# A change to a kernel

A Trainium2 kernel in raw Bass. Each change is traced through the code before it is run; then its result is given, and at the end why.

## The inputs

From the reference program:

~~~python
kernel_name = 'mk_macaron_d1_jaxref_r4_137a34'
_drawn_inputs = setup_inputs
def setup_inputs(seed: int=0):
    np.random.seed(seed)
    _w = jnp.asarray
    def _L0_attn_setup():
        import jax, jax.numpy as jnp
        import numpy as np
        B, N, C = (4, 1370, 256)
        H, DH = (16, C // 16)
        N_ROPE = 1369
        def _rotate_half(x):
            x1, x2 = jnp.split(x, 2, axis=-1)
            return jnp.concatenate([-x2, x1], axis=-1)
        def _rope_apply(x, sin, cos):
            return x * cos + _rotate_half(x) * sin
        key = jax.random.key(seed)
        ks = jax.random.split(key, 7)
        return {'x': jax.random.normal(ks[0], (B, N, C), dtype=jnp.float32), 'sin': jax.random.normal(ks[1], (N_ROPE, DH), dtype=jnp.float32), 'cos': jax.random.normal(ks[2], (N_ROPE, DH), dtype=jnp.float32), 'w_qkv': jax.random.normal(ks[3], (C, 3 * C), dtype=jnp.float32) * C ** (-0.5), 'b_qkv': jax.random.normal(ks[4], (3 * C,), dtype=jnp.float32) * 0.02, 'w_proj': jax.random.normal(ks[5], (C, C), dtype=jnp.float32) * C ** (-0.5), 'b_proj': jax.random.normal(ks[6], (C,), dtype=jnp.float32) * 0.02}
    _L0_attn_in = _L0_attn_setup()
    def _L0_ffn_setup():
        import jax, jax.numpy as jnp
        import numpy as np
        B, T, D, F_FF, E, TOP_K = (8, 512, 256, 1024, 8, 2)
        CAP_FACTOR = 1.25
        key = jax.random.key(seed)
        ks = jax.random.split(key, 7)
        s = 0.02
        return {'x': jax.random.normal(ks[0], (B, T, D), dtype=jnp.float32), 'w_router': jax.random.normal(ks[1], (D, E), dtype=jnp.float32) * s, 'b_router': jnp.zeros((E,), dtype=jnp.float32), 'w1': jax.random.normal(ks[2], (E, D, F_FF), dtype=jnp.float32) * s, 'b1': jnp.zeros((E, F_FF), dtype=jnp.float32), 'w2': jax.random.normal(ks[3], (E, F_FF, D), dtype=jnp.float32) * s, 'b2': jnp.zeros((E, D), dtype=jnp.float32)}
    _L0_ffn_in = _L0_ffn_setup()
    _d = {'L0_attn_x': _L0_attn_in['x'], 'L0_attn_sin': _L0_attn_in['sin'], 'L0_attn_cos': _L0_attn_in['cos'], 'L0_attn_w_qkv': _L0_attn_in['w_qkv'], 'L0_attn_b_qkv': _L0_attn_in['b_qkv'], 'L0_attn_w_proj': _L0_attn_in['w_proj'], 'L0_attn_b_proj': _L0_attn_in['b_proj'], 'L0_ffn_w_router': _L0_ffn_in['w_router'], 'L0_ffn_b_router': _L0_ffn_in['b_router'], 'L0_ffn_w1': _L0_ffn_in['w1'], 'L0_ffn_b1': _L0_ffn_in['b1'], 'L0_ffn_w2': _L0_ffn_in['w2'], 'L0_ffn_b2': _L0_ffn_in['b2']}
    _x0 = _d['L0_attn_x']
    _d['L0_attn_x'] = jax.random.normal(jax.random.fold_in(jax.random.key(seed), 1), (2, 2048, 256), dtype=_x0.dtype)
    del _x0
    return _d
def setup_inputs(seed=0):
    import zlib
    import numpy as np
    out = dict(_drawn_inputs(seed))
    spreads = {'L0_ffn_b_router': (0.0, 0.1), 'L0_ffn_b1': (0.0, 0.318), 'L0_ffn_b2': (0.0, 0.1)}
    factors = {}
    for name, (base, spread) in spreads.items():
        noise = np.random.default_rng([zlib.crc32(name.encode()), seed]).standard_normal(out[name].shape)
        drawn = base * np.exp(spread * noise) if base else spread * noise
        out[name] = jnp.asarray(drawn.astype(out[name].dtype))
    for name, factor in factors.items():
        out[name] = (out[name] * factor).astype(out[name].dtype)
    return out
~~~

## The kernel

This version passes the check below. Parts that the changes do not touch are left out, as marked.

~~~python
from contextlib import ExitStack
import concourse.bass as bass
from concourse import mybir
F32, F32R, BF16, I32 = mybir.dt.float32, mybir.dt.float32r, mybir.dt.bfloat16, mybir.dt.int32
ALU = mybir.AluOpType
ACT = mybir.ActivationFunctionType
AX = mybir.AxisListType
P = 128
B, T, D = 2, 2048, 256
N = B * T
KD = D // P
H, DH = 16, 16
HALF = DH // 2
N_ROPE = 1369
PREFIX = T - N_ROPE
# ... lines 16 to 18 left out
SLOT_TILES = CAP // P
TILES = N // P
CHUNK = 512
CT = CHUNK // P
NCH = N // CHUNK
BCH = T // CHUNK
# ... lines 25 to 27 left out
NH = B * H
KT = T // P
PARTS = 3
# ... lines 31 to 34 left out
FT = 4
HT = P // DH
HH = CAP // 2
def wait(eng, sem, value):
    if not isinstance(value, int) or value > 0:
        eng.wait_ge(sem, value)
def hold(eng, sem, value, passed):
    if not isinstance(value, int) or value > 0:
        eng.wait_ge(sem, value)
        eng.sem_inc(passed, 1)
# ... lines 45 to 48 left out
        self.eng, self.sem, self.base, self.n = eng, sem, 0, 0
    def add(self, ins):
        ins.then_inc(self.sem, 1)
        self.n += 1
# ... lines 53 to 58 left out
def pair_loop(eng, steps, head, body, pairs):
    head()
    at = steps.n if steps else 0
    body(0, False)
    per = steps.n - at if steps else 0
    with eng.Fori(1, pairs - 1) as i:
        if steps:
            steps.restart(i * per + at)
        body(i, False)
    if steps:
        steps.restart((pairs - 1) * per + at)
    body(pairs - 1, True)
def build(nc, x, sin, cos, w_qkv, b_qkv, w_proj, b_proj, w_router, b_router, w1, b1, w2, b2, out):
    ctx = ExitStack()
    def sem(name):
        return ctx.enter_context(nc.semaphore(name))
    def pair(name):
        return [sem(f"{name}{q}") for q in range(2)]
    def sb(scope, name, shape, dt=F32):
        return scope.enter_context(nc.sbuf_tensor(name, shape, dt))
    def ps(scope, name, shape, dt=F32):
        return scope.enter_context(nc.psum_tensor(name, shape, dt))
# ... lines 81 to 83 left out
    max_rows = nc.dram_tensor("max_rows", [2, P, PARTS * 32], BF16).ap()
    attn = nc.dram_tensor("attn", [NH * 32, T], F32).ap()
    rden = nc.dram_tensor("rden", [NH, T], F32).ap()
    with ctx:
# ... lines 88 to 93 left out
        before = sb(ctx, "before", [P, P], BF16)
# ... lines 95 to 100 left out
        wqk = sb(ctx, "wqk", [P, KD, FT * P])
        wv = sb(ctx, "wv", [P, KD, D])
        wp = sb(ctx, "wp", [P, KD, D])
        bqk = sb(ctx, "bqk", [P, FT])
# ... lines 105 to 107 left out
        cosT = sb(ctx, "cosT", [P, T])
        sinT = sb(ctx, "sinT", [P, T])
# ... lines 110 to 112 left out
        passed = [sem(f"passed_{e}") for e in ("dve", "pool", "sp")]
# ... lines 114 to 176 left out
        def prepare(scope):
            wq_nat = sb(scope, "wq_nat", [P, KD, 3 * D])
            tab = sb(scope, "tab", [P, 2, KT, DH])
# ... lines 180 to 185 left out
            def sync(sp):
                sp.dma_start(wq_nat[:], w_qkv.rearrange("(k p) f -> p k f", p=P)).then_inc(small_loaded, 16)
                sp.dma_start(wp[:], w_proj.rearrange("(k p) f -> p k f", p=P)).then_inc(small_loaded, 16)
                sp.dma_start(bv[:], b_qkv[:, 2 * D:3 * D].to_broadcast([P, D])).then_inc(small_loaded, 16)
                sp.dma_start(bp[:], b_proj.to_broadcast([P, D])).then_inc(small_loaded, 16)
                for f in range(FT):
                    for s in range(2):
                        src = b_qkv[0, f * P:(f + 1) * P].rearrange("(h s d) -> s h d", h=HT, s=2)[s]
                        sp.dma_start(bqk[s * 64:(s + 1) * 64, f:f + 1], src).then_inc(small_loaded, 16)
                sp.wait_ge(tab_set, 1)
                t0, p0 = PREFIX // P, PREFIX % P
                for n, src in enumerate((cos, sin)):
                    sp.dma_start(tab[p0:P, n, t0, :], src[0:P - p0, :]).then_inc(tab_loaded, 16)
                    sp.dma_start(tab[:, n, t0 + 1:KT, :],
                                 src[P - p0:N_ROPE, :].rearrange("(t p) d -> p t d", p=P)).then_inc(tab_loaded, 16)
            def gpsimd(pool):
                nc.gpsimd.memset(tab[:, 0], 1.0)
                nc.gpsimd.memset(tab[:, 1], 0.0).then_inc(tab_set, 1)
                pool.wait_ge(small_loaded, 16 * SMALL)
                for k in range(KD):
                    for f in range(FT):
                        dst = wqk[:, k, f * P:(f + 1) * P].rearrange("p (s h d) -> p s h d", s=2, h=HT)
                        src = wq_nat[:, k, f * P:(f + 1) * P].rearrange("p (h s d) -> p s h d", h=HT, s=2)
                        nc.gpsimd.tensor_copy(dst, src)
                nc.gpsimd.tensor_copy(wv[:], wq_nat[:, :, 2 * D:3 * D]).then_inc(weights_made, 1)
                pool.wait_ge(weights_made, 1)
            def vector(dve):
                dve.wait_ge(tab_loaded, 64)
                for g in range(8):
                    n, t0 = g // 4, 4 * (g % 4)
# ... lines 216 to 225 stand in the diff
                    pe.wait_ge(wide_made, g + 1)
                    if g >= 2:
                        pe.wait_ge(tab_written, g - 1)
                    for j in range(4):
                        last = nc.tensor.transpose(prep.banks[g % 2][:, j * P:(j + 1) * P], wide[:, g % 2, j, :], ident[:])
                    last.then_inc(wide_turned, 1)
            def scalar(act):
                for g in range(8):
                    act.wait_ge(wide_turned, g + 1)
                    dst = (cosT, sinT)[g // 4][:, (g % 4) * CHUNK:(g % 4 + 1) * CHUNK]
                    nc.scalar.activation(dst, prep.banks[g % 2], ACT.Copy).then_inc(tab_written, 1)
# ... lines 237 to 257 left out
        def norm_stats(nb, steps, c, q):
            for j in range(CT):
                ins = nc.vector.bn_stats(nb.st[q][:, j, :], nb.x[:, bass.ds(c * CT + j, 1), :].rearrange("p a d -> p (a d)"))
            steps.add(ins)
            steps.settle_alone(passed[0])
            for j in range(CT):
                ins = nc.vector.bn_aggr(nb.mv[q][:, j, :], nb.st[q][:, j, :])
            ins.then_inc(nb.stats, 1)
        def norm_rstd(pool, nb, c, q):
            hold(pool, nb.stats, c + 1, passed[1])
            nc.gpsimd.tensor_scalar(nb.ve[q][:], nb.mv[q][:, :, 1], EPS, None, ALU.add).then_inc(nb.ve_made, 1)
            pool.wait_ge(nb.ve_made, c + 1)
            nc.gpsimd.tensor_tensor(out=nb.rs[q][:], in0=nb.ve[q][:], in1=mhalf[:], op=ALU.pow).then_inc(nb.rstd, 1)
        def norm_apply(dve, nb, c, q):
            wait(dve, nb.turned, c - 1)
            dve.wait_ge(nb.stats, c + 1)
            dve.wait_ge(nb.rstd, c + 1)
            for j in range(CT):
                ins = nc.vector.tensor_scalar(nb.xn[q][:, j, :], nb.x[:, bass.ds(c * CT + j, 1), :].rearrange("p a d -> p (a d)"),
                                              nb.mv[q][:, j, 0:1], nb.rs[q][:, j:j + 1], ALU.subtract, ALU.mult)
            ins.then_inc(nb.normed, 1)
        def norm_turn(pe, nb, c, q):
            pe.wait_ge(nb.normed, c + 1)
            wait(pe, nb.xT_ready, c)
            for k in range(KD):
                for j in range(CT):
                    ins = nc.tensor.transpose(nb.pT[:, k, j * P:(j + 1) * P], nb.xn[q][:, j, k * P:(k + 1) * P], ident[:])
            ins.then_inc(nb.turned, 1)
# ... lines 286 to 295 stand in the diff
                rows = [sb(scope, f"rows{tag}{q}", [P, 2, CT, ROW]) for q in range(2)]
                lg = [sb(scope, f"lg{tag}{q}", [P, CT, NE]) for q in range(2)]
                l2 = [sb(scope, f"l2{tag}{q}", [P, CT, NE]) for q in range(2)]
# ... lines 299 to 313 left out
                gate = sb(scope, f"gate{tag}", [P, 2, CT])
                gsum = sb(scope, f"gsum{tag}", [P, 2, CT])
                dest = [sb(scope, f"dest{tag}{q}", [P, 2, CT], I32) for q in range(2)]
# ... lines 317 to 337 stand in the diff
                def _(sp):
                    if not project:
                        def load(c, q, n):
                            wait(sp, x_loaded[q], 16 * n)
                            sp.dma_start(XR[:, bass.ds(c * CT, CT), :],
                                         x[bass.ds(c * CHUNK, CHUNK), :].rearrange("(t p) d -> p t d", p=P)).then_inc(x_loaded[q], 16)
                        load(0, 0, 0)
                        load(1, 1, 0)
                        start.sync(sp)
                        with sp.Fori(1, NCH // 2) as i:
                            for q in range(2):
                                load(2 * i + q, q, i)
                        quarter = N // 4
                        for g in range(4):
                            sp.wait_ge(routed, 3 + g)
                            if g % 2 == 0:
                                load_weights(sp, g // 2, g // 2)
                            sp.dma_start(resid[m][g * quarter:(g + 1) * quarter, :],
# ... lines 356 to 377 stand in the diff
                        store(q)
                    sp.wait_ge(den_inv, 1)
                    sp.dma_start(reciprocals(1), den[:]).then_inc(rden_stored, 16)
                    sp.wait_ge(rden_stored, 16)
                    with sp.Fori(2, NCH // 2) as i:
                        for q in range(2):
                            load(i, q)
                            store(2 * i + q - 2)
                    for c in (NCH - 2, NCH - 1):
                        store(c)
                @block.tensor
                def _(pe):
                    def attend(c, q):
                        pe.wait_ge(o_made, c + 1)
                        wait(pe, x_ready, c)
                        for j in range(CT):
# ... lines 394 to 400 stand in the diff
                        for j in range(CT):
                            for k in range(KD):
                                ins = nc.tensor.matmul(pL[q][:, j, :], nb.xT[q][:, k, j * P:(j + 1) * P], wr[:, k, :],
                                                       start=(k == 0), stop=(k == KD - 1))
                        ins.then_inc(logits, 1)
# ... lines 406 to 413 left out
                    def head():
                        if project:
                            attend(0, 0)
                            attend(1, 1)
                        else:
                            start.tensor(pe)
                        norm_turn(pe, nb, 0, 0)
                        score(0, 0)
# ... lines 422 to 433 left out
                def _(act):
                    def evacuate(c, q):
                        wait(act, logits, c - 1)
                        norm_evacuate(act, nb, c, q)
                    def body(i, last):
                        for q in range(2):
# ... lines 440 to 446 left out
                            nc.scalar.activation(rows[q][:, :, :, 0:D], nb.xn[q][:].unsqueeze(1).to_broadcast([P, 2, CT, D]),
                                                 ACT.Copy).then_inc(row_copied, 1)
                    def head():
                        if not project:
                            start.scalar(act)
                        evacuate(0, 0)
                    pair_loop(act, None, head, body, NCH // 2)
                @block.gpsimd
                def _(pool):
# ... lines 456 to 468 left out
                    def head():
                        if not project:
                            start.gpsimd(pool)
                        norm_rstd(pool, nb, 0, 0)
                        norm_rstd(pool, nb, 1, 1)
                        pool.wait_ge(slots_ready, 16 * NE * (m + 1))
                    pair_loop(pool, None, head, body, NCH // 2)
                    for q in range(2):
                        pool.wait_ge(scattered[q], 128 * (NCH // 2))
                    pool.wait_ge(spare_ready, 32)
                @block.vector
                def _(dve):
# ... lines 481 to 494 stand in the diff
                        hold(dve, x_ready, c + 1, passed[0])
                    def bc(ap):
                        return ap.unsqueeze(2).to_broadcast([P, CT, NE])
                    def choose(c, q):
                        dve.wait_ge(logits, c + 1)
                        steps.add(nc.vector.tensor_tensor(out=lg[q][:], in0=pL[q],
                                                          in1=br[:].unsqueeze(1).to_broadcast([P, CT, NE]), op=ALU.add))
# ... lines 502 to 519 left out
                        nc.vector.tensor_tensor(out=less[q][:, :, NE], in0=top[q][:, 1, :], in1=top[q][:, 0, :],
                                                op=ALU.subtract).then_inc(less_made, 1)
                    def place(c, q, n):
# ... lines 523 to 545 left out
                        wait(dve, scattered[q], 128 * n)
# ... lines 547 to 555 left out
                        nc.vector.tensor_tensor(out=rows[q][:, :, :, D], in0=gate[:],
                                                in1=gsum[:, 1, :].unsqueeze(1).to_broadcast([P, 2, CT]),
                                                op=ALU.mult).then_inc(routed, 1)
                    def normalise(c, q):
                        wait(dve, row_copied, c - 1)
                        norm_apply(dve, nb, c, q)
                    def head():
                        steps.add(nc.vector.memset(seen[0][:], 0.0))
                        steps.add(nc.vector.memset(seen_b[0][:], 0.0))
# ... lines 565 to 574 stand in the diff
                    def body(i, last):
                        for q in range(2):
                            c = 2 * i + q
                            if project and not last:
                                divide(c + 2, q, i + 1)
                            if not (last and q):
# ... lines 581 to 590 left out
        def experts(m):
            tag = f"e{m}"
            with ExitStack() as scope:
                prep = prepare(scope) if m == 0 else None
                XE = [sb(scope, f"XE{tag}{q}", [P, SLOT_TILES, ROW]) for q in range(2)]
                XT = [sb(scope, f"XT{tag}{p}", [P, KD, CAP], F32R) for p in ("hi", "lo")]
                W1s = [sb(scope, f"W1s{tag}{p}", [P, KD, FF], F32R) for p in ("hi", "lo")]
                W2s = [sb(scope, f"W2s{tag}{p}", [P, KF, D], F32R) for p in ("hi", "lo")]
                hid = [sb(scope, f"hid{tag}{p}", [P, KF, CAP], F32R) for p in ("hi", "lo")]
# ... lines 600 to 610 left out
                o_made, o_out, y_made = sem(f"o_made{tag}"), sem(f"o_out{tag}"), sem(f"y_made{tag}")
# ... lines 612 to 618 left out
                NG = len(GROUPS)
# ... lines 620 to 641 left out
                def _(pe):
                    def turn(e, q, n, g0, g1):
                        pe.wait_ge(x_in[q], 16 * (n + 1))
                        for g in range(g0, g1):
                            a, b = GROUPS[g]
                            wait(pe, x_out, NG * e + g - 1)
                            for j in range(a, b):
                                for k in range(KD):
                                    ins = nc.tensor.transpose(pX[:, (NG * q + g) % 2, k, (j - a) * P:(j - a + 1) * P],
# ... lines 651 to 714 left out
                def _(dve):
                    def evacuate(e, q):
                        for g, (a, b) in enumerate(GROUPS):
                            dve.wait_ge(x_turned, NG * e + g + 1)
                            wait(dve, h_made, KF * e)
                            src = pX[:, (NG * q + g) % 2, :, 0:(b - a) * P]
                            high = XT[0][:, :, a * P:b * P]
                            nc.vector.tensor_copy(high, src).then_inc(xt_hi, 1)
                            dve.wait_ge(xt_hi, NG * e + g + 1)
                            nc.vector.tensor_tensor(out=XT[1][:, :, a * P:b * P], in0=src, in1=high, op=ALU.subtract).then_inc(x_out, 1)
# ... lines 725 to 742 left out
                    def head():
                        low1(0, 0)
                        evacuate(0, 0)
# ... lines 746 to 761 left out
                def _(pool):
# ... lines 763 to 765 left out
                    def low2(e, q):
                        pool.wait_ge(w2_hi, e + 1)
                        nc.gpsimd.tensor_tensor(out=W2s[1][:], in0=W2[q][:], in1=W2s[0][:], op=ALU.subtract).then_inc(w2_lo, 1)
                    def body(i, last):
                        for q in range(2):
                            e = 2 * i + q
                            low2(e, q)
                            wait(pool, added, 16 * SLOT_TILES * e)
# ... lines 774 to 780 left out
        def load_parts(sp, n, dq, dk, sm):
            for s in range(2):
                at = 0
                for part, copies in ((0, 3), (1, 2), (2, 1)):
# ... lines 785 to 789 left out
                    sp.dma_start(dq[rows, :], qs.unsqueeze(0).to_broadcast([copies, HALF, T])).then_inc(sm, 16)
                    sp.dma_start(dk[rows, :], ks[0]).then_inc(sm, 16)
                    at += copies
        def qkv(VA, XR, mq0, mk0, m_loaded):
            with ExitStack() as scope:
                nb = norm_buffers(scope, "q", XR)
                RING = 4
                LAG = 2
                ta = [sb(scope, f"ta{r}", [P, CHUNK]) for r in range(2)]
# ... lines 799 to 805 stand in the diff
                x_loaded = pair("x_loadedq")
# ... lines 807 to 815 stand in the diff
                        wait(sp, x_loaded[q], 16 * n)
                        sp.dma_start(XR[:, bass.ds(c * CT, CT), :],
                                     resid[0][bass.ds(c * CHUNK, CHUNK), :].rearrange("(t p) d -> p t d", p=P)).then_inc(x_loaded[q], 16)
                    for q in range(2):
                        load(q, q, 0)
                    with sp.Fori(1, NCH // 2) as i:
                        for q in range(2):
                            load(2 * i + q, q, i)
                    def store(i, k0, k1):
                        for k in range(k0, k1):
                            q, f = divmod(k, FT)
                            sp.wait_ge(low, ITEMS * i + k + 1)
                            sp.wait_ge(mid, ITEMS * i + k + 1)
# ... lines 829 to 843 stand in the diff
                        norm_turn(pe, nb, c, q)
                    def body(i, last):
                        for q in range(2):
                            c = 2 * i + q
                            pe.wait_ge(nb.xT_ready, c + 1)
                            for f in range(FT):
# ... lines 850 to 855 stand in the diff
                                ins.then_inc(q_made, 1)
                                if f not in (1, 2):
                                    continue
                                g = f - 1
                                wait(pe, v_out, 2 * c + g - 1)
                                for j in range(2):
                                    for k in range(KD):
                                        t = 2 * g + j
                                        ins = nc.tensor.matmul(pV[:, g, j, :], nb.xT[q][:, k, t * P:(t + 1) * P], wv[:, k, :],
                                                               start=(k == 0), stop=(k == KD - 1))
                                ins.then_inc(v_made, 1)
                    pair_loop(pe, None, lambda: turn(0, 0), body, NCH // 2)
                @block.scalar
                def _(act):
# ... lines 870 to 915 stand in the diff
                def _(dve):
                    steps = Steps(dve, steps_sem)
# ... lines 918 to 944 stand in the diff
                            q, f = divmod(k, FT)
                            c = 2 * i + q
# ... lines 947 to 968 stand in the diff
                eq = [sb(scope, f"eq{q}", [MROWS, T], BF16) for q in range(2)]
                ek = [sb(scope, f"ek{q}", [MROWS, T], BF16) for q in range(2)]
                RING = 4
                pt = [sb(scope, f"pt{r}", [P, T]) for r in range(RING)]
# ... lines 973 to 989 left out
                scored, exped, summed, o_out = sem("scored"), sem("expeda"), sem("summeda"), sem("o_outa")
                v_ready, bias_added = sem("v_ready"), sem("bias_added")
                den_loaded, den_inv, den_stored = sem("den_loaded0"), sem("den_inv0"), sem("den_stored0")
# ... lines 993 to 1018 left out
                def _(sp):
                    def max_to_rows(h, q):
# ... lines 1021 to 1023 left out
                        src = max_rows[q].rearrange("(b j) (a i) -> a j b i", b=4, a=PARTS)[:, 0:KT]
                        for a in range(PARTS):
                            sp.dma_start(eq[q][QROWS + a:QROWS + a + 1, :].rearrange("o (j b i) -> o j b i", j=KT, b=4),
                                         src[a:a + 1]).then_inc(m_rows[q], 16)
                    def body(n, q):
# ... lines 1029 to 1035 left out
                        else:
                            if exists(n + 1):
                                wait(sp, scored, HALFS * n)
# ... lines 1039 to 1041 left out
                        if isinstance(n, int) and n == NH - 4:
                            for r in range(2):
                                sp.wait_ge(o_stored[r], 16 * H // 2)
                            sp.dma_start(den[:], denominators(0)).then_inc(den_loaded, 16)
                        if isinstance(n, int) and n == NH - 2:
                            sp.wait_ge(den_inv, 1)
                            sp.dma_start(reciprocals(0), den[:]).then_inc(den_stored, 16)
                        if exists(n + 1):
                            max_to_rows(n + 1, 1 - q)
                            if exists(n + 3):
                                sp.wait_ge(m_reduced, MS * (n + 2))
                                load_parts(sp, n + 3, mq[1 - q], mk[1 - q], m_loaded[1 - q])
                    def store(h, q):
# ... lines 1055 to 1064 stand in the diff
                        if t == 0 and j0 == 0:
                            pe.wait_ge(m_loaded[q], 192 * ((h - q) // 2 + 1 if isinstance(h, int) else h // 2 + 1))
                        for j in range(j0, j1):
                            s = 4 * t + j
                            wait(pe, m_reduced, MS * h + (s - MB + 1 if s else 0))
                            nc.tensor.matmul(pM[:, s % MB, :], mq[q][:, t * P:(t + 1) * P], mk[q][:, j * CHUNK:(j + 1) * CHUNK],
                                             start=True, stop=True).then_inc(m_scored, 1)
                    def scores(n, u, g, q):
                        wait(pe, exped, HALFS * n + 2 * u + g - 1)
                        for j in range(2):
                            ins = nc.tensor.matmul(pS[:, g, j, :], ek[q][:, u * P:(u + 1) * P],
                                                   eq[q][:, (2 * g + j) * CHUNK:(2 * g + j + 1) * CHUNK], start=True, stop=True)
                        ins.then_inc(scored, 1)
                    def values(n, u, q):
                        pe.wait_ge(exped, HALFS * n + 2 * u + 2)
                        if u == 0:
                            pe.wait_ge(v_ready, n + 1)
                            wait(pe, o_out, n)
                        for j in range(4):
                            ins = nc.tensor.matmul(pO[32 * j:32 * (j + 1), :], vh[q][:, u, :], pt[u % RING][:, j * CHUNK:(j + 1) * CHUNK],
                                                   start=(u == 0), stop=(u == KT - 1))
                        ins.then_inc(summed, 1)
# ... lines 1087 to 1116 left out
                def _(act):
                    def evacuate(h, q, uses):
                        act.wait_ge(summed, KT * (h + 1))
                        wait(act, o_stored[q], 16 * uses)
                        nc.scalar.activation(oe[q][:], pO[:], ACT.Copy).then_inc(o_out, 1)
# ... lines 1122 to 1162 left out
                def _(pool):
# ... lines 1164 to 1182 left out
                    def body(n, q):
                        if exists(n + 1):
                            hold(pool, summed, KT * n, passed[1])
                            b = (n + 1) // H
                            h0 = ((n + 1) % H) * DH
                            src = VA[:, bass.ds(b * KT, KT), bass.ds(h0, DH)]
                            nc.gpsimd.tensor_copy(vh[1 - q][:, :, 0:DH], src).then_inc(v_ready, 1)
                            split_maxima(n + 1)
                        if not (isinstance(n, int) and n < 0):
                            xs = XR[:, bass.ds(n, 1), :].rearrange("p a d -> p (a d)")
# ... lines 1193 to 1195 left out
        with ExitStack() as scope:
            XR = sb(scope, "XR0", [P, TILES, D])
            route(0, False, XR, setup(scope))
# ... lines 1199 to 1212 stand in the diff
def kernel(**inputs):
    import numpy as np
    import concourse.bacc as bacc
# ... lines 1216 to 1229 left out
~~~

## The check

Each version is built for the chip and then run in the instruction-level simulator with its race detector on. The run must end, and the outputs must be finite and agree with the reference within bounds. A version can fail by a data race, a semaphore race, a deadlock, NaN or inf, wrong values, a read of memory that it has not written, or a refusal by the build. The simulator fills memory that was never written with NaN and refuses most reads of bytes that still belong to an earlier tile.

## Change 1, to the kernel above

~~~diff
--- before.py
+++ after.py
@@ -216,10 +216,9 @@
                     if g >= 2:
                         dve.wait_ge(wide_turned, g - 1)
                     for s in range(2):
-                        src = s if n == 0 else 1 - s
-                        src = tab[:, n, t0:t0 + 4, src * HALF:(src + 1) * HALF].unsqueeze(2).to_broadcast([P, 4, HT, HALF])
+                        src = tab[:, n, t0:t0 + 4, s * HALF:(s + 1) * HALF].unsqueeze(2).to_broadcast([P, 4, HT, HALF])
                         dst = wide[:, g % 2, :, s * 64:(s + 1) * 64].rearrange("p t (h d) -> p t h d", h=HT)
-                        last = nc.vector.tensor_scalar(dst, src, -1.0 if n == 1 and s == 1 else 1.0, None, ALU.mult)
+                        last = nc.vector.tensor_scalar(dst, src, -1.0 if n == 1 and s == 0 else 1.0, None, ALU.mult)
                     last.then_inc(wide_made, 1)
             def tensor(pe):
                 for g in range(8):
@@ -286,10 +285,18 @@
         def norm_evacuate(act, nb, c, q):
             act.wait_ge(nb.turned, c + 1)
             nc.scalar.activation(nb.xT[q][:], nb.pT[:], ACT.Copy).then_inc(nb.xT_ready, 1)
+        def load_sums(sp, i, q, num, rcp, o_loaded):
+            b, qc = i // 2, 2 * (i % 2) + q
+            for k in range(KD):
+                h0 = b * H + k * HT
+                src = attn[bass.ds(h0 * 32, HT * 32), bass.ds(qc * CHUNK, CHUNK)]
+                sp.dma_start(num[q][:, k], src.rearrange("(h r) t -> h r t", r=32)[:, 0:DH, :]).then_inc(o_loaded[q], 16)
+                src = rden[bass.ds(h0, HT), bass.ds(qc * CHUNK, CHUNK)]
+                sp.dma_start(rcp[q][:, k], src.unsqueeze(1).to_broadcast([HT, DH, CHUNK])).then_inc(o_loaded[q], 16)
         def bank_pair(scope, name):
             banks = ps(scope, name, [P, 2, CHUNK])
             return [banks[:, q, 0:CT * NE].rearrange("p (j e) -> p j e", j=CT) for q in range(2)]
-        def route(m, project, XR, start=None):
+        def route(m, project, XR, start=None, num=None, rcp=None, o_loaded=None):
             tag = f"r{m}"
             with ExitStack() as scope:
                 nb = norm_buffers(scope, tag, XR)
@@ -317,21 +324,19 @@
                 pL = bank_pair(scope, f"pL{tag}")
                 pP = bank_pair(scope, f"pP{tag}")
                 steps_sem = sem(f"dve_steps{tag}")
-                x_loaded = pair(f"x_loaded{tag}")
                 row_copied, logits = sem(f"row_copied{tag}"), sem(f"logits{tag}")
                 masked, prefixed = sem(f"masked{tag}"), sem(f"prefixed{tag}")
                 less_made, exped = sem(f"less_made{tag}"), sem(f"exped{tag}")
                 routed, scattered = sem(f"routed{tag}"), pair(f"scattered{tag}")
-                x_ready, x_stored = sem(f"x_ready{tag}"), sem(f"x_stored{tag}")
                 if project:
-                    num = [sb(scope, f"num{q}", [P, KD, CHUNK]) for q in range(2)]
-                    rcp = [sb(scope, f"rcp{q}", [P, KD, CHUNK]) for q in range(2)]
+                    x_ready, x_stored = sem("x_ready"), sem("x_stored")
                     onT = [sb(scope, f"onT{q}", [P, KD, CHUNK]) for q in range(2)]
                     den = sb(scope, "den1", [P, H * T // P])
                     pY = ps(scope, "pY", [P, 2, 2, D])
                     den_loaded, den_inv, rden_stored = sem("den_loaded"), sem("den_inv"), sem("rden_stored")
-                    o_loaded, o_made, projected = pair("o_loaded"), sem("o_made"), sem("projected")
+                    o_made, projected = sem("o_made"), sem("projected")
                 if not project:
+                    x_loaded = pair("x_loaded")
                     start.bank = nb.pT[:, 0, 0:NE * KF]
                 block = scope.enter_context(nc.Block())
                 @block.sync
@@ -356,22 +361,13 @@
                                          x[g * quarter:(g + 1) * quarter, :]).then_inc(resid_ready[m], 16)
                         return
                     def load(i, q):
-                        if not isinstance(i, int) or i > 0:
-                            hold(sp, o_made, 2 * i + q - 1, passed[2])
-                        b, qc = i // 2, 2 * (i % 2) + q
-                        for k in range(KD):
-                            h0 = b * H + k * HT
-                            src = attn[bass.ds(h0 * 32, HT * 32), bass.ds(qc * CHUNK, CHUNK)]
-                            sp.dma_start(num[q][:, k, :], src.rearrange("(h r) t -> h r t", r=32)[:, 0:DH, :]).then_inc(o_loaded[q], 16)
-                            src = rden[bass.ds(h0, HT), bass.ds(qc * CHUNK, CHUNK)]
-                            sp.dma_start(rcp[q][:, k, :], src.unsqueeze(1).to_broadcast([HT, DH, CHUNK])).then_inc(o_loaded[q], 16)
+                        hold(sp, o_made, 2 * i + q - 1, passed[2])
+                        load_sums(sp, i, q, num, rcp, o_loaded)
                     def store(c):
                         sp.wait_ge(x_ready, c + 1)
                         sp.dma_start(resid[m][bass.ds(c * CHUNK, CHUNK), :].rearrange("(t p) d -> p t d", p=P),
                                      XR[:, bass.ds(c * CT, CT), :]).then_inc(x_stored, 16)
                         hold(sp, x_stored, 16 * (c + 1), passed[2])
-                    load(0, 0)
-                    load(0, 1)
                     sp.dma_start(den[:], denominators(1)).then_inc(den_loaded, 16)
                     for q in range(2):
                         load(1, q)
@@ -394,7 +390,8 @@
                             for k in range(KD):
                                 ins = nc.tensor.matmul(pY[:, j // 2, j % 2, :], onT[q][:, k, j * P:(j + 1) * P], wp[:, k, :],
                                                        start=(k == 0), stop=(k == KD - 1))
-                        ins.then_inc(projected, 1)
+                            if j % 2:
+                                ins.then_inc(projected, 1)
                     def score(c, q):
                         pe.wait_ge(nb.xT_ready, c + 1)
                         wait(pe, masked, c - 1)
@@ -481,14 +478,14 @@
                     steps = Steps(dve, steps_sem)
                     def divide(c, q, n):
                         dve.wait_ge(o_loaded[q], 64 * (n + 1))
-                        wait(dve, projected, c - 1)
-                        nc.vector.tensor_tensor(out=onT[q][:], in0=num[q][:], in1=rcp[q][:], op=ALU.mult).then_inc(o_made, 1)
+                        wait(dve, projected, 2 * (c - 1))
+                        nc.vector.tensor_tensor(out=onT[q][:], in0=num[q], in1=rcp[q], op=ALU.mult).then_inc(o_made, 1)
                     def residual(c, q, n):
                         if not project:
                             hold(dve, x_loaded[q], 16 * (n + 1), passed[0])
                             return
-                        dve.wait_ge(projected, c + 1)
                         for g in range(2):
+                            dve.wait_ge(projected, 2 * c + g + 1)
                             xs = XR[:, bass.ds(c * CT + 2 * g, 2), :]
                             ins = nc.vector.tensor_tensor(out=xs, in0=pY[:, g], in1=xs, op=ALU.add)
                         ins.then_inc(x_ready, 1)
@@ -565,10 +562,11 @@
                         if project:
                             divide(0, 0, 0)
                             divide(1, 1, 0)
-                        for c in range(2):
-                            residual(c, c, 0)
-                            norm_stats(nb, steps, c, c)
+                        residual(0, 0, 0)
+                        norm_stats(nb, steps, 0, 0)
+                        residual(1, 1, 0)
                         normalise(0, 0)
+                        norm_stats(nb, steps, 1, 1)
                         if not project:
                             dve.wait_ge(consts, CONSTS)
                             dve.wait_ge(start.first_loaded, 48)
@@ -799,7 +797,9 @@
                 tb = [sb(scope, f"tb{r}", [P, CHUNK]) for r in range(2)]
                 tr = [sb(scope, f"tr{r}", [P, CHUNK]) for r in range(RING)]
                 rem = [sb(scope, f"rem{r}", [P, CHUNK]) for r in range(RING)]
-                spl = [sb(scope, f"spl{r}", [P, PARTS, CHUNK], BF16) for r in range(RING)]
+                rot = [sb(scope, f"rot{r}", [P, CHUNK]) for r in range(2)]
+                ITEMS = 2 * FT
+                spl = [sb(scope, f"spl{k}", [P, PARTS, CHUNK], BF16) for k in range(ITEMS)]
                 pQ = ps(scope, "pQ", [P, 2, CHUNK])
                 pV = ps(scope, "pV", [P, 2, 2, D])
                 steps_sem = sem("dve_stepsq")
@@ -807,9 +807,9 @@
                 q_made, q_read, summed = sem("q_made"), sem("q_read"), sem("summed")
                 hi, rem_made, mid, low = sem("hi"), sem("rem_made"), sem("mid"), sem("low")
                 v_made, v_out = sem("v_made"), sem("v_out")
-                stored = [sem(f"parts_stored{r}") for r in range(RING)]
+                rotated, tb_made = sem("rotated"), sem("tb_made")
+                stored = [sem(f"parts_stored{k}") for k in range(ITEMS)]
                 block = scope.enter_context(nc.Block())
-                ITEMS = 2 * FT
                 @block.sync
                 def _(sp):
                     def load(c, q, n):
@@ -829,15 +829,15 @@
                             b, qc = i // 2, 2 * (i % 2) + q
                             base = (b * FT + f) * PARTS * P
                             dst = qk_parts[bass.ds(base, PARTS * P), bass.ds(qc * CHUNK, CHUNK)].rearrange("(a p) t -> p a t", a=PARTS)
-                            sp.dma_start(dst, spl[k % RING][:]).then_inc(stored[k % RING], 16)
+                            sp.dma_start(dst, spl[k][:]).then_inc(stored[k], 16)
                     with sp.Fori(0, NCH // 2 - 1) as i:
                         store(i, 0, ITEMS)
-                    for r in range(RING):
-                        sp.wait_ge(stored[r], 16 * (ITEMS // RING) * (NCH // 2 - 1))
+                    for k in range(ITEMS):
+                        sp.wait_ge(stored[k], 16 * (NCH // 2 - 1))
                     load_parts(sp, 0, mq0, mk0, m_loaded[0])
                     store(NCH // 2 - 1, 0, ITEMS)
-                    for r in range(RING):
-                        sp.wait_ge(stored[r], 16 * (ITEMS // RING) * (NCH // 2))
+                    for k in range(ITEMS):
+                        sp.wait_ge(stored[k], 16 * (NCH // 2))
                 @block.tensor
                 def _(pe):
                     def turn(c, q):
@@ -850,6 +850,7 @@
                                 if f == 3 and not (last and q):
                                     turn(c + 1, 1 - q)
                                 wait(pe, q_read, FT * c + f - 1)
+                                wait(pe, rotated, FT * c + f - 1)
                                 for k in range(KD):
                                     ins = nc.tensor.matmul(pQ[:, f % 2, :], wqk[:, k, f * P:(f + 1) * P], nb.xT[q][:, k, :],
                                                            start=(k == 0), stop=(k == KD - 1))
@@ -870,46 +871,66 @@
                     def evacuate(c, q):
                         wait(act, q_made, FT * (c - 1))
                         norm_evacuate(act, nb, c, q)
-                    def high(n, r, uses):
+                    def rotate(n, k):
+                        f = k % FT
+                        act.wait_ge(q_made, n + 1)
+                        wait(act, tb_made, n - 1)
+                        for a, b in ((0, 64), (64, 0)):
+                            ins = nc.scalar.activation(rot[k % 2][a:a + 64, :], pQ[b:b + 64, f % 2, :], ACT.Identity,
+                                                       bias=bqk[b:b + 64, f:f + 1])
+                        ins.then_inc(rotated, 1)
+                    def high(n, k, i):
                         act.wait_ge(summed, n + 1)
-                        wait(act, stored[r], 16 * uses)
-                        nc.scalar.activation(spl[r][:, 0, :], tr[r][:], ACT.Copy).then_inc(hi, 1)
-                    def middle(n, r):
+                        wait(act, stored[k], 16 * i)
+                        nc.scalar.activation(spl[k][:, 0, :], tr[k % RING][:], ACT.Copy).then_inc(hi, 1)
+                    def middle(n, k):
                         act.wait_ge(rem_made, n + 1)
-                        nc.scalar.activation(spl[r][:, 1, :], rem[r][:], ACT.Copy).then_inc(mid, 1)
+                        nc.scalar.activation(spl[k][:, 1, :], rem[k % RING][:], ACT.Copy).then_inc(mid, 1)
                     def body(i, last):
                         for k in range(ITEMS):
                             n = ITEMS * i + k
                             if k % FT == 3 and not (last and k >= FT):
                                 evacuate(2 * i + k // FT + 1, 1 - k // FT)
-                            high(n, k % RING, 2 * i + k // RING)
+                            if not (last and k == ITEMS - 1):
+                                rotate(n + 1, k + 1)
+                            high(n, k, i)
                             if not (isinstance(i, int) and i == 0 and k < LAG):
-                                middle(n - LAG, (k - LAG) % RING)
-                    pair_loop(act, None, lambda: evacuate(0, 0), body, NCH // 2)
+                                middle(n - LAG, (k - LAG) % ITEMS)
+                    def head():
+                        evacuate(0, 0)
+                        rotate(0, 0)
+                    pair_loop(act, None, head, body, NCH // 2)
                     total = ITEMS * (NCH // 2)
                     for n in range(total - LAG, total):
-                        middle(n, n % RING)
+                        middle(n, n % ITEMS)
                 @block.gpsimd
                 def _(pool):
-                    def add(n, k):
-                        pool.wait_ge(q_read, n + 1)
-                        wait(pool, rem_made, n - RING + 1)
-                        nc.gpsimd.tensor_tensor(out=tr[k % RING][:], in0=ta[k % 2][:], in1=tb[k % 2][:], op=ALU.add).then_inc(summed, 1)
-                    def lowest(n, r):
+                    def times_sin(n, k, qc):
+                        pool.wait_ge(rotated, n + 1)
+                        wait(pool, summed, n - 1)
+                        nc.gpsimd.tensor_tensor(out=tb[k % 2][:], in0=rot[k % 2][:], in1=sinT[:, bass.ds(qc * CHUNK, CHUNK)],
+                                                op=ALU.mult).then_inc(tb_made, 1)
+                    def lowest(n, k):
                         pool.wait_ge(mid, n + 1)
-                        nc.gpsimd.tensor_tensor(out=spl[r][:, 2, :], in0=rem[r][:], in1=spl[r][:, 1, :], op=ALU.subtract).then_inc(low, 1)
+                        nc.gpsimd.tensor_tensor(out=spl[k][:, 2, :], in0=rem[k % RING][:], in1=spl[k][:, 1, :],
+                                                op=ALU.subtract).then_inc(low, 1)
                     def body(i, last):
                         for k in range(ITEMS):
                             n = ITEMS * i + k
                             if k % FT == 0 and not (last and k >= FT):
                                 norm_rstd(pool, nb, 2 * i + k // FT + 1, 1 - k // FT)
-                            add(n, k)
+                            if not (last and k == ITEMS - 1):
+                                c = 2 * i + (k + 1) // FT
+                                times_sin(n + 1, k + 1, c % BCH)
                             if not (isinstance(i, int) and i == 0 and k < LAG + 1):
-                                lowest(n - LAG - 1, (k - LAG - 1) % RING)
-                    pair_loop(pool, None, lambda: norm_rstd(pool, nb, 0, 0), body, NCH // 2)
+                                lowest(n - LAG - 1, (k - LAG - 1) % ITEMS)
+                    def head():
+                        norm_rstd(pool, nb, 0, 0)
+                        times_sin(0, 0, 0)
+                    pair_loop(pool, None, head, body, NCH // 2)
                     total = ITEMS * (NCH // 2)
                     for n in range(total - LAG - 1, total):
-                        lowest(n, n % RING)
+                        lowest(n, n % ITEMS)
                     pool.wait_ge(nb.normed, NCH)
                     pool.wait_ge(low, total)
                 @block.vector
@@ -918,27 +939,27 @@
                     def stats(c, q, n):
                         hold(dve, x_loaded[q], 16 * (n + 1), passed[0])
                         norm_stats(nb, steps, c, q)
-                    def rope(n, k, qc):
+                    def times_cos(n, k, qc):
                         f = k % FT
                         dve.wait_ge(q_made, n + 1)
                         wait(dve, summed, n - 1)
-                        cs = cosT[:, bass.ds(qc * CHUNK, CHUNK)]
-                        sn = sinT[:, bass.ds(qc * CHUNK, CHUNK)]
-                        nc.vector.scalar_tensor_tensor(out=ta[k % 2][:], in0=pQ[:, f % 2, :], scalar=bqk[:, f:f + 1], in1=cs,
-                                                       op0=ALU.add, op1=ALU.mult)
-                        for a, b in ((0, 64), (64, 0)):
-                            ins = nc.vector.scalar_tensor_tensor(out=tb[k % 2][a:a + 64, :], in0=pQ[b:b + 64, f % 2, :],
-                                                                 scalar=bqk[b:b + 64, f:f + 1], in1=sn[b:b + 64, :],
-                                                                 op0=ALU.add, op1=ALU.mult)
-                        ins.then_inc(q_read, 1)
+                        nc.vector.scalar_tensor_tensor(out=ta[k % 2][:], in0=pQ[:, f % 2, :], scalar=bqk[:, f:f + 1],
+                                                       in1=cosT[:, bass.ds(qc * CHUNK, CHUNK)], op0=ALU.add, op1=ALU.mult).then_inc(q_read, 1)
+                    def add(n, r):
+                        dve.wait_ge(tb_made, n + 1)
+                        dve.wait_ge(q_read, n + 1)
+                        wait(dve, rem_made, n - RING + 1)
+                        nc.vector.tensor_tensor(out=tr[r][:], in0=ta[r % 2][:], in1=tb[r % 2][:], op=ALU.add).then_inc(summed, 1)
                     def remainder(n, r):
                         dve.wait_ge(hi, n + 1)
                         wait(dve, low, n - RING + 1)
-                        nc.vector.tensor_tensor(out=rem[r][:], in0=tr[r][:], in1=spl[r][:, 0, :], op=ALU.subtract).then_inc(rem_made, 1)
+                        nc.vector.tensor_tensor(out=rem[r % RING][:], in0=tr[r % RING][:], in1=spl[r][:, 0, :],
+                                                op=ALU.subtract).then_inc(rem_made, 1)
                     def head():
                         stats(0, 0, 0)
                         stats(1, 1, 0)
                         norm_apply(dve, nb, 0, 0)
+                        times_cos(0, 0, 0)
                     def body(i, last):
                         for k in range(ITEMS):
                             n = ITEMS * i + k
@@ -947,22 +968,24 @@
                             more = not (last and q)
                             if f == 3 and not last:
                                 stats(c + 2, q, i + 1)
-                            rope(n, k, 2 * (i % 2) + q)
-                            if f == 1 and more:
-                                norm_apply(dve, nb, c + 1, 1 - q)
-                            if not (isinstance(i, int) and i == 0 and k < LAG):
-                                remainder(n - LAG, (k - LAG) % RING)
                             if f in (1, 2):
                                 g = f - 1
                                 dve.wait_ge(v_made, 2 * c + g + 1)
                                 nc.vector.tensor_tensor(out=VA[:, bass.ds(c * CT + 2 * g, 2), :], in0=pV[:, g],
                                                         in1=bv[:].unsqueeze(1).to_broadcast([P, 2, D]), op=ALU.add).then_inc(v_out, 1)
+                            if not (last and k == ITEMS - 1):
+                                times_cos(n + 1, k + 1, (2 * i + (k + 1) // FT) % BCH)
+                            add(n, k % RING)
+                            if f == 1 and more:
+                                norm_apply(dve, nb, c + 1, 1 - q)
+                            if not (isinstance(i, int) and i == 0 and k < LAG):
+                                remainder(n - LAG, (k - LAG) % ITEMS)
                     pair_loop(dve, steps, head, body, NCH // 2)
                     total = ITEMS * (NCH // 2)
                     for n in range(total - LAG, total):
-                        remainder(n, n % RING)
+                        remainder(n, n % ITEMS)
                     dve.wait_ge(v_out, 2 * NCH)
-        def attention(VA, XR, mq0, mk0, m_loaded):
+        def attention(VA, XR, mq0, mk0, m_loaded, num, rcp, o_loaded):
             with ExitStack() as scope:
                 mq = [mq0, sb(scope, "mq1", [QROWS, T], BF16)]
                 mk = [mk0, sb(scope, "mk1", [QROWS, T], BF16)]
@@ -1055,10 +1078,12 @@
                         sp.wait_ge(o_out, h + 1)
                         sp.dma_start(attn[bass.ds(h * 32, 32), :].rearrange("r (j t) -> j r t", j=4), oe[q][:]).then_inc(o_stored[q], 16)
                     run(sp, body)
+                    sp.wait_ge(den_stored, 16)
+                    for q in range(2):
+                        load_sums(sp, 0, q, num, rcp, o_loaded)
                     store(NH - 1, 1)
                     for q in range(2):
                         sp.wait_ge(o_stored[q], 16 * NH // 2)
-                    sp.wait_ge(den_stored, 16)
                 @block.tensor
                 def _(pe):
                     def maxima(h, t, q, j0, j1):
@@ -1199,14 +1224,17 @@
         experts(0)
         with ExitStack() as scope:
             XR = sb(scope, "XR1", [P, TILES, D])
+            num, rcp = ([t[:, q * KD * CHUNK:(q + 1) * KD * CHUNK].rearrange("p (k t) -> p k t", k=KD) for q in range(2)]
+                        for t in (cosT, sinT))
+            o_loaded = pair("o_loaded")
             with ExitStack() as inner:
                 VA = sb(inner, "VA", [P, TILES, D])
                 mq0 = sb(inner, "mq0", [QROWS, T], BF16)
                 mk0 = sb(inner, "mk0", [QROWS, T], BF16)
                 m_loaded = pair("m_loaded")
                 qkv(VA, XR, mq0, mk0, m_loaded)
-                attention(VA, XR, mq0, mk0, m_loaded)
-            route(1, True, XR)
+                attention(VA, XR, mq0, mk0, m_loaded, num, rcp, o_loaded)
+            route(1, True, XR, None, num, rcp, o_loaded)
         experts(1)
 _INS = ["L0_attn_x", "L0_attn_sin", "L0_attn_cos", "L0_attn_w_qkv", "L0_attn_b_qkv", "L0_attn_w_proj", "L0_attn_b_proj",
         "L0_ffn_w_router", "L0_ffn_b_router", "L0_ffn_w1", "L0_ffn_b1", "L0_ffn_w2", "L0_ffn_b2"]
~~~

### Trace

1. The hunks in order.
- `prepare`: the sine half of `wide`, hence `sinT`; the source half index and the sign.
- New `load_sums`: DMAs from `attn` and `rden` into `num[q]`, `rcp[q]`, on `o_loaded[q]`.
- `route`: `x_loaded` only without `project`, `x_ready`/`x_stored` only with it; `num`, `rcp`, `o_loaded` come as arguments.
- Route sync: `load(0, q)` is removed.
- `attend`: `projected` rises twice per chunk; `divide` and `residual` thresholds follow.
- Route vector head: reordered.
- `qkv`: `rot` x2, `spl` x8, `stored` x8, semaphores `rotated`, `tb_made`; work is moved among ACT, Pool and DVE.
- `attention`: `load_sums(sp, 0, q, ...)` after `den_stored`.
- Caller: `num`, `rcp` are views of `cosT`, `sinT`.

2. Sine table. Before, output half 0 used sinT rows 64..127, which held `-sin` of half 0. Now `rot[0:64]` holds x2 plus bias and meets sinT rows 0..63, which hold source half 0 with sign -1: -x2·sin. Rows 64..127 give x1·sin of half 1. The values are those of the rope.

3. Views. `q * KD * CHUNK` is 0 or 1024 and the width is 1024, so two views fill the 2048 columns of `cosT`, fp32. `num[q][:, k]` is [128, 512]; the source is 8 heads x 16 rows x 512. The shapes agree. The last readers of the tables are `times_cos` and `times_sin` in the `qkv` block. The closing waits cover them: every `add` waits for `tb_made` and `q_read`, and Pool ends on `low` = 32. The attention block comes after.

4. Are the sources of the early load complete? i = 0 gives b = 0, heads 0..15. At n = 28 SP waits `o_stored[r]` ≥ 128, which is 8 stores per parity. Could later stores fill that count? `evacuate` waits `o_stored[q]` at 16 * uses before reusing `oe[q]`, and `store` waits `o_out`, so one store per semaphore is in flight and the count stands for heads 0..15. `rden` for batch 0 is written by `reciprocals(0)`, now followed by `sp.wait_ge(den_stored, 16)` before the loads. The Trainium skill's page on DMA asks for exactly such a wait on the full count. Store of head 31 touches other rows. No cycle: that DMA was issued at n = 30.

5. Consumption. Four DMAs per q give 64; `divide(0,0,0)` waits 64. `load(1, q)` waits `o_made` ≥ 1 + q, so the view is rewritten only after its divide has completed. Second use waits 128. The DMAs crossing the block boundary write tables at outer scope, not released memory.

6. `projected`. For chunk c the values are 2c+1 after j = 1 and 2c+2 after j = 3. `residual` waits 2c+g+1 and reads `pY[:, g]`, 2 x 256 x 4 = 2048 bytes, one bank, while TensorE fills the other. `attend(c+1)` waits `x_ready` ≥ c+1 before rewriting either. `divide(c)` waits 2(c-1), that is, chunks through c-2 complete, so `onT[q]` is free. For c = 7 that is 12.

7. Vector head of route. `normalise(0, 0)` waits `rstd` ≥ 1; Pool's first `norm_rstd` needs `stats` ≥ 1, already issued. `residual(1, 1, 0)` needs `projected` 3 and 4; `attend(1, 1)` needs `o_made` 2 and `x_ready` 1, both earlier. The number of `steps` additions is unchanged, so `per` stays valid. `norm_stats(1)` follows `residual(1)`. No cycle.

8. `rot`, `ta`, `tb` reuse, item n. `rotate(n)` waits `tb_made` ≥ n-1, so item n-2 was read. `times_sin(n)` and `times_cos(n)` wait `summed` ≥ n-1, so `add(n-2)` is complete. `add(n)` waits `tb_made` n+1 and `q_read` n+1, which covers the same-engine read of `ta`.

9. `tr`, `rem`, `spl`. `add(n)` waits `rem_made` n-3: item n-4 left `tr`, and its `hi` came before. `remainder(n)` waits `low` n-3, so `middle(n-4)` and `lowest(n-4)` are done with `rem`. `spl[k]` waits `stored[k]` ≥ 16i; at i = 3 that is 48, three stores. Middle index (k-2)%8 names the buffer item n-2 used; %RING of it matches since 8 is a multiple of 4. SP waits 48 before `load_parts`, 64 at the end.

10. The turn of a pair. At k = 7, `times_cos(n+1, 8, ...)` uses f = 0, `ta[0]`, column chunk (2i+2)%4: 2, 0, 2 for i = 0, 1, 2. At k = 3 it is (2i+1)%4. `add` in the next trip uses k = 0, `ta[0]`. The last trip skips k = 7, item 32 never exists.

11. Deadlock in `qkv`? Chunk c, f = 3: PE turns c+1 first and needs `normed` c+2. DVE gives it at f = 1, after `times_cos(4c+2)` and `add(4c+1)`. The former needs PE item 4c+2, before the turn. The latter needs `times_sin(4c+1)`, in Pool's trip 4c, and `rotate(4c+1)`, in ACT's trip 4c. `norm_rstd(c+1)` needs stats issued at f = 3 of chunk c-1, or in the head. ACT's `rotate(4c+3)` in trip 4c+2 then meets its `q_made`. `evacuate(c+1)` precedes `rotate(4c+4)`, which needs that transposed chunk. V: DVE's wait 2c+1 at f = 1 is met right after PE item 4c+1. Trip 0: heads yield item 0, then Pool's `norm_rstd(1)` precedes item 1. No cycle.

12. `pQ` rewriting. PE item n waits both `q_read` and `rotated` ≥ n-1, so item n-2 left bank n%2 on both readers.

13. Can ACT and DVE meet in one bank? Both `rotate(n)` and `times_cos(n)` start on `q_made` ≥ n+1 and read `pQ[:, f % 2]`, all four quadrants; nothing orders them. The Trainium skill's PSUM page says that ScalarE-read with VectorE-read in one bank and quadrant does raise PSUM_COLLISION and mostly corrupts data. On silicon this is a fault. As a memory race it is read against read, with no write between; whether the simulator's check counts two reads is not printed. This stays open.

14. Legality. `rotate` crosses partitions 64→0 and 0→64, with bias starting where the input starts; ACT reads PSUM and writes SBUF. Pool's operands are all SBUF. `add` and `times_cos` start at partition 0 throughout. `bqk` was loaded in the first route.

15. Space and semaphores. `qkv` grows by 4 x 3072 + 2 x 2048 = 16384 bytes; the full total cannot be formed with the left-out buffers. Semaphores: +4 `stored`, +2 new, -2 `x_loaded`, -2 `x_ready`/`x_stored`: net +2, base count not printed.

16. Weighing. Every write-read pair is closed. The riskiest new access of that kind is the DMA into `cosT`/`sinT` during attention, closed by the end of the `qkv` block and `sp.wait_ge(den_stored, 16)`. The rest is the pair of unordered PSUM reads, a chip hazard that a detector of conflicting writes would not report, and the unseen totals. A pass is the likelier forecast, with B as the main alternative.

Verdict before the run: it passes the check (chance of passing: 72 in 100).

### Result

The version failed with a data race.

~~~text
PsumBankConflict: PSUM bank conflict (core 0): Activation READ(pQ) and the earlier DVE READ(pQ) both use PSUM bank 2, partitions 64-95, and nothing orders them: the earlier instruction is DVE instruction #679 and engine Activation is only synchronized with DVE instructions through #678.
Prior Instruction I-5147 : DVE TensorScalarPtr wait:S[q_made]>=1 out=[dt.float32@ta0_set:[[512, 128], [1, 512]]] in=[dt.float32@pQ_set:[[1024, 128], [1, 512]], dt.float32@bqk_set:[[4, 128], [1, 1]], dt.float32@cosT_set:[[2048, 128], [1, 512]]] op0=AluOpType.add reverse0=False op1=AluOpType.mult reverse1=False apply_transpose=False is_tensor_scalar_addr=False is_scalar_tensor_tensor=True is_tensor_tensor_scan=False negate_second_output=False  update:S[q_read]++1
Current Instruction I-4637 : ACT Activation wait:S[q_made]>=1 out=[dt.float32@rot0_set:[[512, 64], [1, 512]]] in=[dt.float32@pQ_set+65536:[[1024, 64], [1, 512]], dt.float32@bqk_set+256:[[4, 64], [1, 1]], 1, 0] func=ActivationFunctionType.Identity 
  F
~~~

## Trying a fix

Step 13 found it. The message's Activation READ(pQ) on partitions 64-95 is `rotate`'s first half (b = 64); DVE #679 is a `times_cos`. Both carry q_made>=1, so item 0, in `pQ[:, 0]`, PSUM bank 2; ACT is synchronized only through #678. The last line is cut.

~~~diff
--- before.py
+++ after.py
@@ -875,4 +875,5 @@
                         f = k % FT
                         act.wait_ge(q_made, n + 1)
+                        act.wait_ge(q_read, n + 1)
                         wait(act, tb_made, n - 1)
                         for a, b in ((0, 64), (64, 0)):
~~~

`rotate(n)` now follows `times_cos(n)`; item n+2 already waits for both. DVE issues `times_cos(n + 1)` before `add(n)`, needing only `add(n-1)` and PE's item n+1. ACT's `evacuate` still precedes `rotate`, so no cycle appears. `q_read` rises on one engine in order. No space or semaphore is added. A fault hidden behind this early stop, in attention or the second route, is the main risk. Chance of passing: 83 in 100.

The patched version passed the check.

The run confirms that the one added wait, `act.wait_ge(q_read, n + 1)`, lets the whole kernel pass; it was not run on a chip. The patch cures the fault. It gives up the overlap of an item's two `pQ` reads. "needing only `add(n-1)` and PE's item n+1" is false: in DVE's program order `times_cos(n + 1)` also stands behind `dve.wait_ge(v_made, 2 * c + g + 1)` at f = 1 and 2.

## Why change 1 failed

The rule that decides is in the message and agrees with the Trainium skill's PSUM page: two engines on one bank and quadrant at once collide, ScalarE-read with VectorE-read included, with error 1004 and mostly wrong data. Before the change DVE alone read `pQ` here, in `rope`, so its reads had one queue's order. A chip would be harmed if the reads overlap; this kernel was not run on one.

The trace in hindsight. Step 13 found the exact pair: both "start on `q_made` ≥ n+1 and read `pQ[:, f % 2]`, all four quadrants; nothing orders them". It then left the finding open as "read against read". Step 16 turned that doubt into "a chip hazard that a detector of conflicting writes would not report" and forecast a pass. The PSUM page counts reads against reads as a collision, and that rule, with the two printed waits on `q_made`, showed the hazard before the run. The text of the check does not say whether its race detector applies the rule to two reads, but that gap gave no ground for step 16 to assume that it would not.

Steps 4, 6, 8, 9 and 12 hold on recount, as do the 16384 bytes and the net +2 semaphores of step 15. Step 14's "`bqk` was loaded in the first route" is false: the DMAs into `bqk` stand in `prepare`, which `experts(0)` calls. That block still comes before `qkv`, so the slip changes nothing. Step 12's two waits order the matmul after each reader, not the readers against each other. The patched version supplies that missing order with one wait in `rotate`.

To carry over. When a change gives a PSUM tile a second reading engine, look for a wait, direct or through a chain of waits, that orders the two readers of the same bank and quadrant, and treat its absence as a conflict even though neither writes.
